# A change to a kernel

A Trainium2 kernel in raw Bass. Each change is traced through the code before it is run; then its result is given, and at the end why.

## The inputs

From the reference program:

~~~python
kernel_name = 'mk_xattn_ffn_d1_seqx_r8_74f95d'
~~~

The reference program's inputs, by name, type and shape:

~~~text
x: float32 [4, 256, 256]
itok_BxS_13_99985: int32 [4, 256]
ctx_2048: float32 [4, 256, 256]
L0_ffn_router_w: float32 [16, 256]
L0_ffn_e_bias: float32 [16]
L0_ffn_gate_up_proj: float32 [16, 192, 256]
L0_ffn_down_proj: float32 [16, 256, 96]
L0_ffn_shared_gate_w: float32 [96, 256]
L0_ffn_shared_up_w: float32 [96, 256]
L0_ffn_shared_down_w: float32 [256, 96]
~~~

## The kernel

This version passes the check below. Parts that the changes do not touch are left out, as marked.

~~~python
from contextlib import ExitStack
import concourse.bass as bass
from concourse import mybir
F32 = mybir.dt.float32
F32R = mybir.dt.float32r
I32 = mybir.dt.int32
U8 = mybir.dt.uint8
BF16 = mybir.dt.bfloat16
ALU = mybir.AluOpType
ACT = mybir.ActivationFunctionType
AX = mybir.AxisListType
P = 128
TOKENS = 1024
D = 256
KC = D // P
HALF = 512
HALVES = TOKENS // HALF
TT = HALF // P
E1 = 4
VOCAB = 12500
PER_EXPERT = VOCAB // E1
EPS = 1e-5
E2 = 16
TOP = 4
I = 96
CH = E2 * I // P
ITEMS = CH + 1
RW = I
SHK = P + I
SH = KC * SHK
CW = 2 * KC * P
GU = SH + CH * CW
WARM_UP = 20
LAG = 2
SENTINEL = -3.0e38
MARK = 3.0e38
STAGE = 1024
SLOTS = 4
GROUP = 32
BY_MATMUL = 2
GROUPS = BY_MATMUL * P // GROUP
SPREADS = 4
RING = HALVES * KC
NORMS = 2 * HALVES
BY_VECTOR = ((0, 2), (0, 2), (0, 1), (0, 2))
def weight_pieces():
    pieces = [("ctx", e * KC * D, KC * D) for e in range(E1)]
    pieces += [("gu", 0, SH), ("gu", SH, STAGE), ("wd0", 0, D)]
    for c in range(0, CH, STAGE // D):
        pieces += [("wd", c * D, STAGE)]
        pieces += [("gu", SH + at * CW, STAGE) for at in range(c + 2, min(c + 6, CH), STAGE // CW)]
    return pieces
def build(nc, x_d, xt_d, ids_d, ctx_d, bias_d, gu_d, wd0_d, wd_d, consts_d, out_d):
    pieces = weight_pieces()
    piece_at = {(what, at): n for n, (what, at, _) in enumerate(pieces)}
    early_pieces = 9
    with ExitStack() as ctx:
        def sb(name, shape, dt=F32):
            return ctx.enter_context(nc.sbuf_tensor(name, shape, dt))
        def sem(name):
            return ctx.enter_context(nc.semaphore(name))
# ... lines 62 to 70 left out
        consts_sb = sb("consts_sb", [P, P + E2 + GROUPS])
# ... lines 72 to 81 left out
        xn = sb("xn", [P, TT, D])
        xn_hi = sb("xn_hi", [P, HALVES, KC, HALF], F32R)
        xn_lo = sb("xn_lo", [P, HALVES, KC, HALF], F32R)
# ... lines 85 to 95 left out
        weight = sb("weight", [P, TT, E2])
        wsum = sb("wsum", [P, TT])
        wsume = sb("wsume", [P, TT])
        winv = sb("winv", [P, TT])
        comb_parts = sb("comb_parts", [P, TT, 3 * E2], F32R)
        combt = sb("combt", [P, HALF], F32R)
        comb_row = sb("comb_row", [P, HALVES, HALF])
        comb_d = nc.dram_tensor("comb_d", (HALVES, E2, HALF), F32, kind="Internal").ap()
        bank = [ctx.enter_context(nc.psum_tensor(f"bank{n}", [P, HALF], F32)) for n in range(8)]
        work = bank[0:4]
        first_ring = bank[0:4] + bank[6:8]
        acc = bank[6:8]
        x_in = [sem(f"x_in{n}") for n in range(3)]
        slot_in = [sem(f"slot_in{s}") for s in range(SLOTS)]
        ids_in, xt_in, bias_in, consts_in = sem("ids_in"), sem("xt_in"), sem("bias_in"), sem("consts_in")
        out_written = sem("out_written")
        w_hi, w_lo = sem("w_hi"), sem("w_lo")
        consts, warm_set = sem("consts"), sem("warm_set")
        spread_in = [sem(f"spread_in{s}") for s in range(SPREADS)]
        rows_out, rows_copied = [sem(f"rows_out{h}") for h in range(HALVES)], sem("rows_copied")
        combt_zero, pick_rows_set, x1_copied = sem("combt_zero"), sem("pick_rows_set"), sem("x1_copied")
        dstep = sem("dstep")
        varied, powered, shifted = sem("varied"), sem("powered"), sem("shifted")
        normed_v, normed_a = sem("normed_v"), sem("normed_a")
        x1_turned = sem("x1_turned")
        side_done = sem("side_done")
        xhi_done, xlo_done = sem("xhi_done"), sem("xlo_done")
        z_done, z_first, z_silu, h1_done = sem("z_done"), sem("z_first"), sem("z_silu"), sem("h1_done")
        h1_high = sem("h1_high")
        z_picked = sem("z_picked")
        x1_done = sem("x1_done")
        rw_done, logits_done, scored, combined, combt_done = sem("rw_done"), sem("logits_done"), sem("scored"), sem("combined"), sem("combt_done")
        gate_done, up_done, silu_done, prod_done = sem("gate_done"), sem("up_done"), sem("silu_done"), sem("prod_done")
        hid_done, hhi_done, hlo_done, down_done = sem("hid_done"), sem("hhi_done"), sem("hlo_done"), sem("down_done")
        acc_done, out_ready = sem("acc_done"), sem("out_ready")
        early = 8
        items = [(0, c) for c in range(early + 1)] + [(1, 0)]
        items += [(0, c) for c in range(early + 1, ITEMS)] + [(1, c) for c in range(1, ITEMS)]
        N = len(items)
        place = {item: g for g, item in enumerate(items)}
        side_order = [("n1", 0, 0, 4), ("n1", 0, 1, 5), ("n1", 1, 0, 4), ("n1", 1, 1, 5),
                      ("n2", 0, 0, 4), ("n2", 0, 1, 5), ("router", 0, 0, 5)]
        for g in range(1, N):
# ... lines 139 to 150 left out
        side_at = {u[:3]: n for n, u in enumerate(side_order)}
        def wait_side_read(eng, b, n):
            before = [u for u in side_order[:n] if u[3] == b]
            if not before:
                return
            what, h, k, _ = before[-1]
            if what in ("n1", "n2"):
                count = (HALVES * KC if what == "n2" else 0) + h * KC + k + 1
                eng.wait_ge(xhi_done, count)
                eng.wait_ge(xlo_done, count)
            elif what == "x1":
                eng.wait_ge(x1_copied, k + 1)
            elif what == "spread":
                eng.wait_ge(prod_done, routed(place[h, k]))
            elif what == "router":
                eng.wait_ge(scored, h + 1)
            else:
                eng.wait_ge(rows_copied, h + 1)
        ring_order = [("z", n, e) for n in range(6) for e in range(E1)]
        ring_order += [("z", 6, 0), ("z", 6, 1), ("x1", 0, 0), ("x1", 0, 1), ("z", 6, 2), ("z", 6, 3)]
        ring_order += [("z", 7, 0), ("z", 7, 1), ("gate", 0, 0), ("up", 0, 0), ("z", 7, 2), ("z", 7, 3)]
        ring_at = {u: n for n, u in enumerate(ring_order)}
        def ring_bank(what, n, e):
            return first_ring[ring_at[what, n, e] % len(first_ring)]
        def wait_ring_read(eng, what, n, e):
            at = ring_at[what, n, e] - len(first_ring)
            if at < 0:
                return
            what, n, e = ring_order[at]
            if what == "z" and e == 0:
                eng.wait_ge(z_first, n + 1)
            elif what == "z":
                eng.wait_ge(z_picked, n * (E1 - 1) + e)
            elif what == "x1":
                eng.wait_ge(normed_v, (HALVES + 1) * TT // 2)
                eng.wait_ge(normed_a, (HALVES + 1) * TT // 2)
        def side_bank(what, h, c):
            return bank[side_order[side_at[what, h, c]][3]]
        def widths(c):
            return I if c == 0 else P
        def gu_cols(c, k, up):
            if c == 0:
                at = k * SHK + up * P
                return slice(at, at + I)
            at = SH + (c - 1) * CW + (k * 2 + up) * P
            return slice(at, at + P)
        def outs(h):
            last = h == HALVES - 1
            parts = [2 if last and k == KC - 1 else 1 for k in range(KC)]
            return [(k, slice(n * HALF // parts[k], (n + 1) * HALF // parts[k])) for k in range(KC) for n in range(parts[k])]
        def parts_of_chunk(c):
            at = (c - 1) * P
            return [(max(e * I, at) - at, min((e + 1) * I, at + P) - at, e)
                    for e in range(at // I, (at + P - 1) // I + 1)]
        def by_dma(g):
            return routed(g) - 1 - BY_MATMUL
        def spread(n):
            if n % SPREADS < 2:
                return x[:, 0:TT].rearrange("p t d -> p (t d)")[:, n % SPREADS * HALF:(n % SPREADS + 1) * HALF]
            return ids[:, (n % SPREADS - 2) * HALF:(n % SPREADS - 1) * HALF].bitcast(F32)
        def gu_piece(c):
            return piece_at["gu", 0 if c == 0 else SH + (c - 1) * CW // STAGE * STAGE]
        def wd_piece(c):
            return piece_at["wd0", 0] if c == 0 else piece_at["wd", (c - 1) * D // STAGE * STAGE]
        mixes = [(layer, h, m) for layer in (1, 2) for h in range(HALVES) for m in range(KC)]
        mixed = {mix: n for n, mix in enumerate(mixes)}
        def wait_mixed(eng, n):
            layer, h, m = mixes[n]
            eng.wait_ge(h1_done if layer == 1 else x1_done, h * KC + m + 1)
        downs = [place[h, c] for h in range(HALVES) for c in range(ITEMS)]
        downs_at = {g: [g] for g in range(N)}
# ... lines 222 to 226 left out
        def routed(g):
            return sum(c > 0 for _, c in items[:g + 1])
        def wait_down(eng, g):
            h, c = items[g]
            if c == ITEMS - 1:
                eng.wait_ge(acc_done, (h + 1) * KC)
            else:
                eng.wait_ge(down_done, downs.index(g) + 1 - h)
        def gate_bank(g):
            return work[2 * ((g + 1) % 2)]
        def up_bank(g):
            return work[2 * ((g + 1) % 2) + 1]
        def piece_aps(n):
# ... lines 240 to 245 left out
            if what == "gu":
                return gu_d[:, at:at + cols], st, gu_hi[:, at:at + cols], gu_lo[:, at:at + cols]
            if what == "wd0":
                st = stage[0:I, n % SLOTS, 0:cols]
                return wd0_d, st, wd_hi[0:I, 0], wd_lo[0:I, 0]
            hi = wd_hi[:, 1:, :].rearrange("p c d -> p (c d)")[:, at:at + cols]
            lo = wd_lo[:, 1:, :].rearrange("p c d -> p (c d)")[:, at:at + cols]
            return wd_d[:, at:at + cols], st, hi, lo
        def tile_to_norm(n, t):
            if n != HALVES:
                return x[:, n % HALVES * TT + t]
            at = t % (TT // KC) * D
            return ring_bank("x1", 0, t // (TT // KC))[:, at:at + D]
        def wait_normed(eng, n, t):
            mine = t in BY_VECTOR[n]
            before = sum((u in BY_VECTOR[n]) == mine for u in range(t))
            eng.wait_ge(normed_v if mine else normed_a, n * TT // 2 + before + 1)
        block = ctx.enter_context(nc.Block())
        @block.sync
        def _(sp):
            def load_piece(n):
                if n >= SLOTS:
                    sp.wait_ge(w_hi, n - SLOTS + 1)
                    sp.wait_ge(w_lo, n - SLOTS + 1)
                dram, st, _, _ = piece_aps(n)
                sp.dma_start(st, dram).then_inc(slot_in[n % SLOTS], 16)
            sp.dma_start(x[:, 0:TT // 2], x_d[:, 0:TT // 2]).then_inc(x_in[0], 16)
            sp.dma_start(x[:, TT // 2:TT], x_d[:, TT // 2:TT]).then_inc(x_in[1], 16)
            load_piece(0)
            sp.dma_start(consts_sb[:], consts_d).then_inc(consts_in, 16)
            for n in range(1, SLOTS):
                load_piece(n)
            sp.dma_start(x[:, TT:], x_d[:, TT:]).then_inc(x_in[2], 16)
            sp.dma_start(ids[:], ids_d.partition_broadcast(P)).then_inc(ids_in, 16)
            sp.dma_start(xt[:], xt_d).then_inc(xt_in, 16)
            sp.dma_start(bias[:], bias_d.partition_broadcast(P)).then_inc(bias_in, 16)
            for n in range(SLOTS, len(pieces) - 2):
                load_piece(n)
            def write_output(h):
                for n, (k, t) in enumerate(outs(h)):
                    sp.wait_ge(out_ready, h * KC + n + 1)
                    s = slice(h * HALF + t.start, h * HALF + t.stop)
                    sp.dma_start(out_d[:, k, s], xt[:, k, s]).then_inc(out_written, 16)
            def write_rows(h):
                sp.wait_ge(rows_copied, h + 1)
                sp.dma_start(comb_d[h], comb_row[2 * E2:3 * E2, h]).then_inc(rows_out[h], 16)
                sp.wait_ge(rows_out[h], 16)
            def spread_rows(g):
                h, c = items[g]
                n = by_dma(g)
                if n >= SPREADS:
                    sp.wait_ge(prod_done, n + BY_MATMUL - SPREADS + 1)
                for first, last, e in parts_of_chunk(c):
                    sp.dma_start(spread(n)[first:last],
                                 comb_d[h, e].partition_broadcast(last - first)).then_inc(spread_in[n % SPREADS], 16)
            write_rows(0)
            for g in range(BY_MATMUL + 1, N):
                if g == place[1, 1]:
                    write_rows(1)
                if items[g][1] > 0:
                    spread_rows(g)
                if g in (4, 6):
                    load_piece(len(pieces) - 2 + (g == 6))
                if g == place[1, SPREADS]:
                    write_output(0)
            write_output(1)
            sp.wait_ge(out_written, 16 * sum(len(outs(h)) for h in range(HALVES)))
        @block.gpsimd
        def _(pool):
            nc.gpsimd.memset(warm[:], 0.0).then_inc(warm_set, 1)
            nc.gpsimd.memset(power[:], -0.5).then_inc(consts, 1)
            nc.gpsimd.memset(biased[:, :, E2:], SENTINEL).then_inc(consts, 1)
            pool.wait_ge(consts, 2)
            def low_part(n):
                pool.wait_ge(w_hi, n + 1)
                pool.wait_ge(slot_in[n % SLOTS], 16 * (n // SLOTS + 1))
                _, st, hi, lo = piece_aps(n)
                if pieces[n][2] < STAGE:
                    nc.gpsimd.tensor_tensor(lo, st, hi.bitcast(F32), ALU.subtract).then_inc(w_lo, 1)
                    return
                for part in range(2):
                    s = slice(part * STAGE // 2, (part + 1) * STAGE // 2)
                    ins = nc.gpsimd.tensor_tensor(lo[:, s], st[:, s], hi[:, s].bitcast(F32), ALU.subtract)
                ins.then_inc(w_lo, 1)
            def rstd_of(n, count, cols=slice(0, TT)):
                pool.wait_ge(varied, count)
                nc.gpsimd.tensor_tensor(rstd[:, n, cols], vareps[:, n, cols], power[:, cols], ALU.pow).then_inc(powered, 1)
            nc.gpsimd.memset(combt[:].bitcast(F32), 0.0).then_inc(combt_zero, 1)
            rstd_of(0, 1, slice(0, TT // 2))
            rstd_of(0, 2, slice(TT // 2, TT))
            for n in range(E1):
                low_part(n)
            rstd_of(1, 3)
            pool.wait_ge(consts_in, 16)
            nc.gpsimd.tensor_copy(pick_rows[:], consts_sb[:, P + E2:].unsqueeze(2).to_broadcast([P, GROUPS, GROUP])).then_inc(pick_rows_set, 1)
            for n in range(E1, early_pieces):
                low_part(n)
            rstd_of(2, 4)
            low_part(early_pieces)
            low_part(early_pieces + 1)
            rstd_of(3, 5)
            for n in range(early_pieces + 2, len(pieces)):
                low_part(n)
        @block.scalar
        def _(act):
            def high_part(n):
                act.wait_ge(slot_in[n % SLOTS], 16 * (n // SLOTS + 1))
                _, st, hi, _ = piece_aps(n)
                nc.scalar.activation(hi, st, ACT.Copy).then_inc(w_hi, 1)
            def x_high(what, h, k):
                act.wait_ge(side_done, side_at[what, h, k] + 1)
                if what == "n2":
                    act.wait_ge(z_done, (mixed[1, h, KC - 1] + 1) * E1)
                nc.scalar.activation(xn_hi[:, h, k], side_bank(what, h, k)[:], ACT.Copy).then_inc(xhi_done, 1)
            def first_z(n):
                act.wait_ge(z_done, n * E1 + 1)
                if n >= 2:
                    wait_mixed(act, n - 2)
                nc.scalar.activation(prod[:, n % 2], ring_bank("z", n, 0)[:], ACT.Copy).then_inc(z_first, 1)
            def apply_norm(n, tiles=range(TT)):
                act.wait_ge(shifted, n + 2 if n > 0 or tiles[0] > 0 else 1)
                if n > 0:
                    what, hh = [("n1", 0), ("n1", 1), ("n2", 0)][n - 1]
                    act.wait_ge(side_done, side_at[what, hh, 1] + 1)
                for t in tiles:
                    if t not in BY_VECTOR[n]:
                        nc.scalar.activation(xn[:, t], tile_to_norm(n, t), ACT.Identity, bias=shift[:, n, t:t + 1],
                                             scale=rstd[:, n, t:t + 1]).then_inc(normed_a, 1)
            def silu_z(n):
                act.wait_ge(z_picked, (n + 1) * (E1 - 1))
                if n >= 2:
                    wait_mixed(act, n - 2)
                nc.scalar.activation(act_sb[:, n % 2], prod[:, n % 2], ACT.Silu).then_inc(z_silu, 1)
            def score(h):
                nc.scalar.preload_act_table(ACT.Sigmoid)
                act.wait_ge(side_done, side_at["router", h, 0] + 1)
                if h:
                    act.wait_ge(combined, h)
                nc.scalar.activation(scores[:].rearrange("p t e -> p (t e)"),
                                     side_bank("router", h, 0)[:, 0:TT * E2], ACT.Sigmoid).then_inc(scored, 1)
                nc.scalar.preload_act_table(ACT.Silu)
            def combine_rows(h):
                act.wait_ge(combt_zero, 1)
                act.wait_ge(side_done, side_at["combt", h, 0] + 1)
                if h == 0:
                    nc.scalar.activation(combt[0:2 * E2], side_bank("combt", h, 0)[0:2 * E2, :], ACT.Copy).then_inc(combt_done, 1)
                nc.scalar.activation(comb_row[2 * E2:3 * E2, h], side_bank("combt", h, 0)[2 * E2:3 * E2, :], ACT.Copy).then_inc(rows_copied, 1)
            def copy_x1(h):
                act.wait_ge(normed_v, HALVES * TT // 2)
                for pair in range(KC):
                    act.wait_ge(side_done, side_at["x1", h, pair] + 1)
                    at = h * TT + pair * (TT // KC)
                    nc.scalar.activation(x[:, at:at + TT // KC].rearrange("p t d -> p (t d)"),
                                         side_bank("x1", h, pair)[:], ACT.Copy).then_inc(x1_copied, 1)
            def router_logits(h):
                act.wait_ge(gate_done, place[h, 0] + 1)
                if h:
                    act.wait_ge(side_done, side_at["router", h - 1, 0] + 1)
                nc.scalar.activation(logits[RW:, :], gate_bank(place[h, 0])[RW:, :], ACT.Copy).then_inc(logits_done, 1)
            def silu_gate(g):
                w = widths(items[g][1])
                act.wait_ge(gate_done, g + 1)
                if g >= 2:
                    act.wait_ge(hid_done, g - 1)
                else:
                    act.wait_ge(h1_done, HALVES * KC)
                nc.scalar.activation(act_sb[0:w, g % 2], gate_bank(g)[0:w, :], ACT.Silu).then_inc(silu_done, 1)
            def hid_high(g):
                w = widths(items[g][1])
                act.wait_ge(hid_done, g + 1)
                if g in former:
                    wait_down(act, former[g])
                elif g < RING:
                    act.wait_ge(z_done, (mixed[2, g // KC, KC - 1] + 1) * E1)
                nc.scalar.activation(h_hi[0:w, slot[g]], hid[0:w, g % 2], ACT.Copy).then_inc(hhi_done, 1)
            nc.scalar.preload_act_table(ACT.Silu)
            apply_norm(0, range(TT // 2))
            high_part(0)
            apply_norm(0, range(TT // 2, TT))
            high_part(1)
            x_high("n1", 0, 0)
            x_high("n1", 0, 1)
            high_part(2)
            high_part(3)
            first_z(0)
            apply_norm(1)
            silu_z(0)
            first_z(1)
            x_high("n1", 1, 0)
            x_high("n1", 1, 1)
            silu_z(1)
            first_z(2)
            high_part(4)
            silu_z(2)
# ... lines 440 to 478 left out
        def _(dve):
            steps = [0]
            def step(ins):
                steps[0] += 1
                ins.then_inc(dstep, 1)
                return steps[0]
            def tile_stats(n, t):
                if n > HALVES:
                    dve.wait_ge(x1_copied, t // (TT // KC) + 1)
                elif n == HALVES:
                    dve.wait_ge(x1_turned, t // (TT // KC) + 1)
                step(nc.vector.bn_stats(stats[:, t], tile_to_norm(n, t)))
            def layer_norm_vars(n, tiles=range(TT)):
                dve.wait_ge(dstep, steps[0])
                for t in tiles:
                    step(nc.vector.bn_aggr(meanvar[:, n, t], stats[:, t]))
                dve.wait_ge(dstep, steps[0])
                s = slice(tiles[0], tiles[-1] + 1)
                nc.vector.tensor_scalar(vareps[:, n, s], meanvar[:, n, s, 1], EPS, None, ALU.add).then_inc(varied, 1)
            def layer_norm_apply(n, tiles=range(TT)):
                dve.wait_ge(powered, n + 2 if n > 0 or tiles[0] > 0 else 1)
                s = slice(tiles[0], tiles[-1] + 1)
                nc.vector.scalar_tensor_tensor(out=shift[:, n, s], in0=meanvar[:, n, s, 0], scalar=-1.0, in1=rstd[:, n, s],
                                               op0=ALU.mult, op1=ALU.mult).then_inc(shifted, 1)
                if n > 0:
                    what, hh = [("n1", 0), ("n1", 1), ("n2", 0)][n - 1]
                    dve.wait_ge(side_done, side_at[what, hh, 1] + 1)
                for t in tiles:
                    if t in BY_VECTOR[n]:
                        nc.vector.tensor_scalar(xn[:, t], tile_to_norm(n, t), meanvar[:, n, t, 0:1], rstd[:, n, t:t + 1],
                                                ALU.subtract, ALU.mult).then_inc(normed_v, 1)
            def x_low(what, h, k):
                n = (HALVES * KC if what == "n2" else 0) + h * KC + k
                dve.wait_ge(xhi_done, n + 1)
                dve.wait_ge(side_done, side_at[what, h, k] + 1)
                nc.vector.tensor_tensor(xn_lo[:, h, k], side_bank(what, h, k)[:], xn_hi[:, h, k].bitcast(F32),
                                        ALU.subtract).then_inc(xlo_done, 1)
            def thresholds(h, experts=range(1, E1)):
                dve.wait_ge(ids_in, 16)
                for e in experts:
                    last = step(nc.vector.tensor_scalar(beyond[:, e - 1, h * HALF:(h + 1) * HALF],
                                                        ids[:, h * HALF:(h + 1) * HALF],
                                                        float(e * PER_EXPERT), None, ALU.is_ge))
                return last
            def pick(n, masked, experts=range(1, E1)):
                h = mixes[n][1]
                dve.wait_ge(z_first, n + 1)
                dve.wait_ge(dstep, masked)
                for e in experts:
                    dve.wait_ge(z_done, n * E1 + e + 1)
                    if e > 1:
                        dve.wait_ge(z_picked, n * (E1 - 1) + e - 1)
                    nc.vector.copy_predicated(prod[:, n % 2], beyond[:, e - 1, h * HALF:(h + 1) * HALF],
                                              ring_bank("z", n, e)[:]).then_inc(z_picked, 1)
            def hidden_1(n):
                _, h, m = mixes[n]
                b = h * KC + m
                dve.wait_ge(z_silu, b + 1)
                last = step(nc.vector.tensor_tensor(hid[:, b % 2], act_sb[:, n % 2], prod[:, n % 2], ALU.mult))
                dve.wait_ge(dstep, last)
                nc.vector.tensor_scalar(h_hi[:, b], hid[:, b % 2], 1.0, None, ALU.mult).then_inc(h1_high, 1)
                dve.wait_ge(h1_high, b + 1)
                nc.vector.tensor_tensor(h_lo[:, b], hid[:, b % 2], h_hi[:, b].bitcast(F32),
                                        ALU.subtract).then_inc(h1_done, 1)
            def add_block_1(n):
                _, h, m = mixes[n]
                dve.wait_ge(xt_in, 16)
                dve.wait_ge(z_picked, (n + 1) * (E1 - 1))
                o = xt[:, m, h * HALF:(h + 1) * HALF]
                nc.vector.tensor_tensor(o, prod[:, n % 2], o, ALU.add).then_inc(x1_done, 1)
            def router_low_rows():
                n = gu_piece(0)
                dve.wait_ge(w_hi, n + 1)
                dve.wait_ge(w_lo, n + 1)
                hi, lo = (w[:, 0:SH].rearrange("p (k c) -> p k c", k=KC) for w in (gu_hi, gu_lo))
                nc.vector.tensor_copy(hi[:, :, RW + E2:RW + 2 * E2], lo[:, :, RW:RW + E2].bitcast(F32)).then_inc(rw_done, 1)
            def mark_best(h):
                dve.wait_ge(scored, h + 1)
# ... lines 557 to 569 left out
            def normalise_scores(h, marks):
                if h:
                    dve.wait_ge(side_done, side_at["combt", h - 1, 0] + 1)
                dve.wait_ge(dstep, marks)
                last = step(nc.vector.scalar_tensor_tensor(out=weight[:], in0=marked[:, :, 0:E2], scalar=MARK, in1=scores[:],
# ... lines 575 to 587 left out
                dve.wait_ge(dstep, last)
                nc.vector.tensor_tensor(low, comb, high.bitcast(F32), ALU.subtract).then_inc(combined, 1)
            def product(g):
                if items[g][1] == 0:
# ... lines 592 to 594 left out
                if n < 0:
                    dve.wait_ge(side_done, side_at["spread", *items[g]] + 1)
                    rows = side_bank("spread", *items[g])[:]
                else:
                    dve.wait_ge(spread_in[n % SPREADS], 16 * sum(
                        len(parts_of_chunk(items[m][1])) for m in range(1, g + 1)
                        if items[m][1] > 0 and by_dma(m) >= 0 and by_dma(m) % SPREADS == n % SPREADS))
                    rows = spread(n)
                if g < 2:
                    dve.wait_ge(x1_done, HALVES * KC)
                nc.vector.tensor_tensor(prod[:, g % 2], act_sb[:, g % 2], rows, ALU.mult).then_inc(prod_done, 1)
            def hidden_2(g):
                w = widths(items[g][1])
                if items[g][1] == 0:
                    dve.wait_ge(silu_done, g + 1)
                else:
                    dve.wait_ge(prod_done, routed(g))
                dve.wait_ge(up_done, g + 1)
                if g >= 2:
                    dve.wait_ge(hhi_done, g - 1)
                src = (act_sb if items[g][1] == 0 else prod)[0:w, g % 2]
                nc.vector.tensor_tensor(hid[0:w, g % 2], src, up_bank(g)[0:w, :], ALU.mult).then_inc(hid_done, 1)
            def hid_low(g):
                w = widths(items[g][1])
                dve.wait_ge(hhi_done, g + 1)
                nc.vector.tensor_tensor(h_lo[0:w, slot[g]], hid[0:w, g % 2], h_hi[0:w, slot[g]].bitcast(F32),
                                        ALU.subtract).then_inc(hlo_done, 1)
            def output(h):
                for n, (k, t) in enumerate(outs(h)):
                    dve.wait_ge(acc_done, h * KC + k + 1)
                    o = xt[:, k, h * HALF + t.start:h * HALF + t.stop]
                    nc.vector.tensor_tensor(o, acc[k][:, t], o, ALU.add).then_inc(out_ready, 1)
            for n, tiles in enumerate((range(TT // 2), range(TT // 2, TT))):
                dve.wait_ge(x_in[n], 16)
                for t in tiles:
                    tile_stats(0, t)
                layer_norm_vars(0, tiles)
            for n, tiles in enumerate((range(TT // 2), range(TT // 2, TT))):
                layer_norm_apply(0, tiles)
            x_low("n1", 0, 0)
            x_low("n1", 0, 1)
            dve.wait_ge(x_in[2], 16)
            for t in range(TT):
                tile_stats(1, t)
            layer_norm_vars(1)
            masked = [thresholds(0)]
            pick(0, masked[0], [1])
            layer_norm_apply(1)
            pick(0, masked[0], [2, 3])
            hidden_1(0)
            x_low("n1", 1, 0)
            x_low("n1", 1, 1)
            pick(1, masked[0])
            masked.append(thresholds(1))
# ... lines 649 to 696 left out
        def _(pe):
            def side_wait(what, h, c):
                u = side_at[what, h, c]
                b = side_order[u][3]
                wait_side_read(pe, b, u)
                return bank[b]
            def norm_transposes(what, n, h):
                banks = [side_wait(what, h, k) for k in range(KC)]
                for t in range(TT):
                    wait_normed(pe, n, t)
                    for k in range(KC):
                        ins = nc.tensor.transpose(banks[k][:, t * P:(t + 1) * P], xn[:, t, k * P:(k + 1) * P],
                                                  consts_sb[:, 0:P])
                        if t == TT - 1:
                            ins.then_inc(side_done, 1)
            def x1_transposes(h, pair):
                pe.wait_ge(x1_done, (h + 1) * KC)
                if h == 0:
                    wait_ring_read(pe, "x1", 0, pair)
                    b = ring_bank("x1", 0, pair)
                else:
                    b = side_wait("x1", h, pair)
                for t in range(TT // KC):
                    at = h * HALF + (pair * (TT // KC) + t) * P
                    for k in range(KC):
                        ins = nc.tensor.transpose(b[:, t * D + k * P:t * D + (k + 1) * P], xt[:, k, at:at + P],
                                                  consts_sb[:, 0:P])
                ins.then_inc(x1_turned if h == 0 else side_done, 1)
            def mix(n, between={}):
                layer, h, m = mixes[n]
                f = slice(m * P, (m + 1) * P)
                if layer == 1:
                    parts = [(xn_hi[:, h, k], xn_lo[:, h, k]) for k in range(KC)]
                else:
                    parts = [(h_hi[:, h * KC + k], h_lo[:, h * KC + k]) for k in range(KC)]
                def operands(k, low):
                    if layer == 1:
                        pe.wait_ge(xlo_done if low else xhi_done, h * KC + k + 1)
                    else:
                        pe.wait_ge(h1_done if low else h1_high, h * KC + k + 1)
                def term(e, k, a, b, start=False, stop=False):
                    return nc.tensor.matmul(ring_bank("z", n, e)[:], (ctx_hi, ctx_lo)[a][:, e, k, f], parts[k][b],
                                            start=start, stop=stop)
                for e in range(E1):
                    if n == 0:
                        pe.wait_ge(w_hi, e + 1)
                    wait_ring_read(pe, "z", n, e)
                    for k in range(KC):
                        if e == 0:
                            operands(k, False)
                        term(e, k, 0, 0, start=(k == 0))
                        if n == 0 and k == 0:
                            pe.wait_ge(w_lo, e + 1)
                        term(e, k, 1, 0)
                        if e == 0:
                            operands(k, True)
                        ins = term(e, k, 0, 1, stop=(k == KC - 1))
                    ins.then_inc(z_done, 1)
                    if e in between:
                        between[e]()
            def router(h):
                pe.wait_ge(logits_done, h + 1)
                b = side_wait("router", h, 0)
                for t in range(TT):
                    ins = nc.tensor.matmul(b[:, t * E2:(t + 1) * E2], logits[RW:, t * P:(t + 1) * P],
                                           consts_sb[RW:, P:P + E2], start=True, stop=True)
                ins.then_inc(side_done, 1)
            def combine_transposes(h):
                pe.wait_ge(combined, h + 1)
                b = side_wait("combt", h, 0)
                for t in range(TT):
                    ins = nc.tensor.transpose(b[0:3 * E2, t * P:(t + 1) * P], comb_parts[:, t].bitcast(F32), consts_sb[:, 0:P])
                ins.then_inc(side_done, 1)
            def spread_weights(g):
                h, c = items[g]
                pe.wait_ge(pick_rows_set, 1)
                pe.wait_ge(combt_done, h + 1)
                b = side_wait("spread", h, c)
                rows = pick_rows[:, (c - 1) * P // GROUP:c * P // GROUP].rearrange("p g r -> p (g r)")
                nc.tensor.matmul(b[:], rows, combt[:], start=True, stop=True).then_inc(side_done, 1)
            def gate_or_up(g, up):
                h, c = items[g]
                w = widths(c)
                if h == 0:
                    n = gu_piece(c)
                    pe.wait_ge(w_hi, n + 1)
                    pe.wait_ge(w_lo, n + 1)
                if c == 0:
                    pe.wait_ge(rw_done, 1)
                if g == 0:
                    wait_ring_read(pe, "up" if up else "gate", 0, 0)
                elif g == 1 and not up:
                    pe.wait_ge(z_first, len(mixes))
                elif g == 1:
                    pe.wait_ge(z_picked, (len(mixes) - 1) * (E1 - 1) + 1)
                elif up:
                    pe.wait_ge(hid_done, g - 1)
# ... lines 794 to 798 left out
                for k in range(KC):
# ... lines 800 to 802 left out
                    if c == 0:
                        pe.wait_ge(xhi_done, (HALVES + h) * KC + k + 1)
                        nc.tensor.matmul(out[0:rows, :], gu_hi[:, wide], xn_hi[:, h, k], start=(k == 0), stop=False)
                        nc.tensor.matmul(out[0:w, :], gu_lo[:, cols], xn_hi[:, h, k], start=False, stop=False)
                        pe.wait_ge(xlo_done, (HALVES + h) * KC + k + 1)
                    else:
                        nc.tensor.matmul(out[:], gu_lo[:, cols], xn_hi[:, h, k], start=(k == 0), stop=False)
                        nc.tensor.matmul(out[:], gu_hi[:, cols], xn_hi[:, h, k], start=False, stop=False)
                    ins = nc.tensor.matmul(out[0:rows, :], gu_hi[:, wide], xn_lo[:, h, k], start=False, stop=(k == KC - 1))
                ins.then_inc(up_done if up else gate_done, 1)
            def down(g, outputs=range(KC)):
                h, c = items[g]
                w = widths(c)
                if h == 0:
                    n = wd_piece(c)
                    pe.wait_ge(w_hi, n + 1)
                    pe.wait_ge(w_lo, n + 1)
                if g == 0:
                    pe.wait_ge(z_picked, len(mixes) * (E1 - 1))
                elif c == 0:
                    pe.wait_ge(out_ready, h * KC)
                hi, lo = h_hi[0:w, slot[g]], h_lo[0:w, slot[g]]
                for k in outputs:
                    cols = slice(k * P, (k + 1) * P)
                    pe.wait_ge(hhi_done, g + 1)
                    nc.tensor.matmul(acc[k][:], wd_lo[0:w, c, cols], hi, start=(c == 0), stop=False)
                    nc.tensor.matmul(acc[k][:], wd_hi[0:w, c, cols], hi, start=False, stop=False)
                    pe.wait_ge(hlo_done, g + 1)
                    ins = nc.tensor.matmul(acc[k][:], wd_hi[0:w, c, cols], lo, start=False, stop=(c == ITEMS - 1))
                    if c == ITEMS - 1:
                        ins.then_inc(acc_done, 1)
                if c < ITEMS - 1 and KC - 1 in outputs:
                    ins.then_inc(down_done, 1)
            pe.wait_ge(warm_set, 1)
            for _ in range(WARM_UP):
                nc.tensor.matmul(bank[7][:], warm[:, 0:P], warm[:], start=True, stop=True)
            pe.wait_ge(consts_in, 16)
            norm_transposes("n1", 0, 0)
            mix(0)
            mix(1, {1: lambda: norm_transposes("n1", 1, 1)})
            for n in range(2, 6):
                mix(n)
            mix(6, {1: lambda: (x1_transposes(0, 0), x1_transposes(0, 1))})
            mix(7, {0: lambda: norm_transposes("n2", 2, 0),
                    1: lambda: (gate_or_up(0, False), gate_or_up(0, True), router(0))})
            for g in range(1, N):
                gate_or_up(g, False)
                if g == 1:
                    combine_transposes(0)
                gate_or_up(g, True)
                if g <= BY_MATMUL:
                    spread_weights(g)
# ... lines 855 to 869 left out
def kernel(**inputs):
# ... lines 871 to 877 left out
    def feature_major(*mats):
        return np.stack([m.T.reshape(KC, P, m.shape[0]).transpose(1, 0, 2) for m in mats], axis=2)
# ... lines 880 to 886 left out
    arrays = {
# ... lines 888 to 895 left out
        "consts_d": np.concatenate([np.eye(P), np.tile(np.eye(E2), (P // E2, 1)), chosen], axis=1).astype(np.float32),
# ... lines 897 to 899 left out
    aps = [nc.dram_tensor(k, v.shape, mybir.dt.from_np(v.dtype), kind="ExternalInput").ap() for k, v in arrays.items()]
    out = nc.dram_tensor("out_d", (P, KC, TOKENS), F32, kind="ExternalOutput").ap()
# ... lines 902 to 906 left out
~~~

## The check

Each version is built for the chip and then run in the instruction-level simulator with its race detector on. The run must end, and the outputs must be finite and agree with the reference within bounds. A version can fail by a data race, a semaphore race, a deadlock, NaN or inf, wrong values, a read of memory that it has not written, or a refusal by the build. The simulator fills memory that was never written with NaN and refuses most reads of bytes that still belong to an earlier tile. The race detector takes semaphore waits and drains, with what follows from them, as order. Queue order serves between TensorE's matmuls and transposes, except in the row-tile case below; on another engine it does not order a compute instruction's write after an earlier compute instruction's read, whatever the distance. It also counts as data races, when nothing orders them, two engines on one PSUM bank and 32-partition quadrant, reads included; two matmuls from different row tiles of one tiling mode into one bank and quadrant; and two Pool instructions in which different Q7 cores both read or both write the same 16 partitions, the cores being counted from each operand's start partition. A wait on an engine's compute instruction covers its earlier compute instructions. Most reads of SBUF or PSUM bytes last written under another tensor's name are refused, padding included.

## Change 1, to the kernel above

~~~diff
--- before.py
+++ after.py
@@ -42,7 +42,9 @@
 SPREADS = 4
 RING = HALVES * KC
 NORMS = 2 * HALVES
-BY_VECTOR = ((0, 2), (0, 2), (0, 1), (0, 2))
+FIRST_TILES = 3
+PAIR = HALF // KC
+BY_VECTOR = ((0, 2, 3), (0, 2), (0, 1), (0, 2))
 def weight_pieces():
     pieces = [("ctx", e * KC * D, KC * D) for e in range(E1)]
     pieces += [("gu", 0, SH), ("gu", SH, STAGE), ("wd0", 0, D)]
@@ -182,8 +184,8 @@
             elif what == "z":
                 eng.wait_ge(z_picked, n * (E1 - 1) + e)
             elif what == "x1":
-                eng.wait_ge(normed_v, (HALVES + 1) * TT // 2)
-                eng.wait_ge(normed_a, (HALVES + 1) * TT // 2)
+                eng.wait_ge(normed_v, sum(len(BY_VECTOR[m]) for m in range(HALVES + 1)))
+                eng.wait_ge(normed_a, sum(TT - len(BY_VECTOR[m]) for m in range(HALVES + 1)))
         def side_bank(what, h, c):
             return bank[side_order[side_at[what, h, c]][3]]
         def widths(c):
@@ -259,7 +261,8 @@
         def wait_normed(eng, n, t):
             mine = t in BY_VECTOR[n]
             before = sum((u in BY_VECTOR[n]) == mine for u in range(t))
-            eng.wait_ge(normed_v if mine else normed_a, n * TT // 2 + before + 1)
+            earlier = sum((u in BY_VECTOR[m]) == mine for m in range(n) for u in range(TT))
+            eng.wait_ge(normed_v if mine else normed_a, earlier + before + 1)
         block = ctx.enter_context(nc.Block())
         @block.sync
         def _(sp):
@@ -331,8 +334,9 @@
                 pool.wait_ge(varied, count)
                 nc.gpsimd.tensor_tensor(rstd[:, n, cols], vareps[:, n, cols], power[:, cols], ALU.pow).then_inc(powered, 1)
             nc.gpsimd.memset(combt[:].bitcast(F32), 0.0).then_inc(combt_zero, 1)
-            rstd_of(0, 1, slice(0, TT // 2))
-            rstd_of(0, 2, slice(TT // 2, TT))
+            rstd_of(0, 1, slice(0, FIRST_TILES))
+            rstd_of(0, 2, slice(FIRST_TILES, TT))
+            pool.wait_ge(normed_v, len(BY_VECTOR[0]))
             for n in range(E1):
                 low_part(n)
             rstd_of(1, 3)
@@ -357,6 +361,13 @@
                 if what == "n2":
                     act.wait_ge(z_done, (mixed[1, h, KC - 1] + 1) * E1)
                 nc.scalar.activation(xn_hi[:, h, k], side_bank(what, h, k)[:], ACT.Copy).then_inc(xhi_done, 1)
+            def first_x_high():
+                act.wait_ge(side_done, side_at["n1", 0, 0] + 1)
+                nc.scalar.activation(xn_hi[:, 0, :, 0:PAIR], side_bank("n1", 0, 0)[:].rearrange("p (k c) -> p k c", k=KC), ACT.Copy)
+                act.wait_ge(side_done, side_at["n1", 0, 1] + 1)
+                for k in range(KC):
+                    nc.scalar.activation(xn_hi[:, 0, k, PAIR:], side_bank("n1", 0, 1)[:, k * PAIR:(k + 1) * PAIR],
+                                         ACT.Copy).then_inc(xhi_done, 1)
             def first_z(n):
                 act.wait_ge(z_done, n * E1 + 1)
                 if n >= 2:
@@ -391,7 +402,7 @@
                     nc.scalar.activation(combt[0:2 * E2], side_bank("combt", h, 0)[0:2 * E2, :], ACT.Copy).then_inc(combt_done, 1)
                 nc.scalar.activation(comb_row[2 * E2:3 * E2, h], side_bank("combt", h, 0)[2 * E2:3 * E2, :], ACT.Copy).then_inc(rows_copied, 1)
             def copy_x1(h):
-                act.wait_ge(normed_v, HALVES * TT // 2)
+                act.wait_ge(normed_v, sum(len(BY_VECTOR[m]) for m in range(HALVES)))
                 for pair in range(KC):
                     act.wait_ge(side_done, side_at["x1", h, pair] + 1)
                     at = h * TT + pair * (TT // KC)
@@ -419,12 +430,10 @@
                     act.wait_ge(z_done, (mixed[2, g // KC, KC - 1] + 1) * E1)
                 nc.scalar.activation(h_hi[0:w, slot[g]], hid[0:w, g % 2], ACT.Copy).then_inc(hhi_done, 1)
             nc.scalar.preload_act_table(ACT.Silu)
-            apply_norm(0, range(TT // 2))
             high_part(0)
-            apply_norm(0, range(TT // 2, TT))
+            apply_norm(0, range(FIRST_TILES))
             high_part(1)
-            x_high("n1", 0, 0)
-            x_high("n1", 0, 1)
+            first_x_high()
             high_part(2)
             high_part(3)
             first_z(0)
@@ -513,6 +522,14 @@
                 dve.wait_ge(side_done, side_at[what, h, k] + 1)
                 nc.vector.tensor_tensor(xn_lo[:, h, k], side_bank(what, h, k)[:], xn_hi[:, h, k].bitcast(F32),
                                         ALU.subtract).then_inc(xlo_done, 1)
+            def first_x_low():
+                dve.wait_ge(xhi_done, 1)
+                nc.vector.tensor_tensor(xn_lo[:, 0, :, 0:PAIR], side_bank("n1", 0, 0)[:].rearrange("p (k c) -> p k c", k=KC),
+                                        xn_hi[:, 0, :, 0:PAIR].bitcast(F32), ALU.subtract)
+                for k in range(KC):
+                    dve.wait_ge(xhi_done, k + 1)
+                    nc.vector.tensor_tensor(xn_lo[:, 0, k, PAIR:], side_bank("n1", 0, 1)[:, k * PAIR:(k + 1) * PAIR],
+                                            xn_hi[:, 0, k, PAIR:].bitcast(F32), ALU.subtract).then_inc(xlo_done, 1)
             def thresholds(h, experts=range(1, E1)):
                 dve.wait_ge(ids_in, 16)
                 for e in experts:
@@ -624,15 +641,15 @@
                     dve.wait_ge(acc_done, h * KC + k + 1)
                     o = xt[:, k, h * HALF + t.start:h * HALF + t.stop]
                     nc.vector.tensor_tensor(o, acc[k][:, t], o, ALU.add).then_inc(out_ready, 1)
-            for n, tiles in enumerate((range(TT // 2), range(TT // 2, TT))):
-                dve.wait_ge(x_in[n], 16)
-                for t in tiles:
-                    tile_stats(0, t)
-                layer_norm_vars(0, tiles)
-            for n, tiles in enumerate((range(TT // 2), range(TT // 2, TT))):
-                layer_norm_apply(0, tiles)
-            x_low("n1", 0, 0)
-            x_low("n1", 0, 1)
+            for t in range(TT):
+                dve.wait_ge(x_in[t // (TT // 2)], 16)
+                tile_stats(0, t)
+                if t == FIRST_TILES - 1:
+                    layer_norm_vars(0, range(FIRST_TILES))
+            layer_norm_vars(0, range(FIRST_TILES, TT))
+            layer_norm_apply(0, range(FIRST_TILES))
+            layer_norm_apply(0, range(FIRST_TILES, TT))
+            first_x_low()
             dve.wait_ge(x_in[2], 16)
             for t in range(TT):
                 tile_stats(1, t)
@@ -709,6 +726,16 @@
                                                   consts_sb[:, 0:P])
                         if t == TT - 1:
                             ins.then_inc(side_done, 1)
+            def first_transposes():
+                for pair in range(KC):
+                    b = side_wait("n1", 0, pair)
+                    for t in range(TT // KC):
+                        wait_normed(pe, 0, pair * (TT // KC) + t)
+                        for k in range(KC):
+                            at = k * PAIR + t * P
+                            ins = nc.tensor.transpose(b[:, at:at + P], xn[:, pair * (TT // KC) + t, k * P:(k + 1) * P],
+                                                      consts_sb[:, 0:P])
+                    ins.then_inc(side_done, 1)
             def x1_transposes(h, pair):
                 pe.wait_ge(x1_done, (h + 1) * KC)
                 if h == 0:
@@ -741,12 +768,21 @@
                     if n == 0:
                         pe.wait_ge(w_hi, e + 1)
                     wait_ring_read(pe, "z", n, e)
-                    for k in range(KC):
+                    for k in range(KC if n == 0 else 0):
                         if e == 0:
                             operands(k, False)
                         term(e, k, 0, 0, start=(k == 0))
-                        if n == 0 and k == 0:
-                            pe.wait_ge(w_lo, e + 1)
+                    for k in range(KC if n == 0 else 0):
+                        if e == 0:
+                            operands(k, True)
+                        term(e, k, 0, 1)
+                    for k in range(KC if n == 0 else 0):
+                        pe.wait_ge(w_lo, e + 1)
+                        ins = term(e, k, 1, 0, stop=(k == KC - 1))
+                    for k in range(KC if n > 0 else 0):
+                        if e == 0:
+                            operands(k, False)
+                        term(e, k, 0, 0, start=(k == 0))
                         term(e, k, 1, 0)
                         if e == 0:
                             operands(k, True)
@@ -837,7 +873,7 @@
             for _ in range(WARM_UP):
                 nc.tensor.matmul(bank[7][:], warm[:, 0:P], warm[:], start=True, stop=True)
             pe.wait_ge(consts_in, 16)
-            norm_transposes("n1", 0, 0)
+            first_transposes()
             mix(0)
             mix(1, {1: lambda: norm_transposes("n1", 1, 1)})
             for n in range(2, 6):
~~~

### Trace

1. Hunks in order.
   - `FIRST_TILES = 3`, `PAIR = 256`; `BY_VECTOR[0]` becomes `(0, 2, 3)`.
   - `wait_ring_read`, `wait_normed`, `copy_x1`: counts for `normed_v`/`normed_a` become sums.
   - Pool: `rstd_of` splits 3 + 1, plus a new wait on `normed_v`.
   - Scalar: new `first_x_high` (banks 4 and 5, `xn_hi`, `xhi_done`); start order altered.
   - Vector: new `first_x_low` (same banks, `xn_lo`, `xlo_done`); stats/apply loop rebuilt.
   - PE: `first_transposes` (banks 4, 5, `side_done`); `mix(0)` terms reordered around `w_lo`.

2. Counts of the normalisation. For n = 0 Vector does tiles 0, 2, 3 (`normed_v` 1, 2, 3) and Scalar does tile 1 (`normed_a` 1). `wait_normed(pe, 0, t)` asks v1, a1, v2, v3 for t = 0..3. For n = 1, `earlier` is 3 for Vector and 1 for Scalar, so t = 0 asks v4 and t = 1 asks a2. For n = 2 the bases are 5 and 3. The x1 ring wait becomes 3 + 2 + 2 = 7 and 1 + 2 + 2 = 5, which are the totals after n = 2. `copy_x1` asks 5, the total after n = 1. All agree.

3. Vars and apply. Stats of t = 0, 1 follow `x_in[0]`, those of t = 2, 3 follow `x_in[1]`. After t = 2, `layer_norm_vars(0, range(3))` waits `dstep` 3, aggregates three, waits again, and raises `varied` to 1. Then t = 3 gives `varied` 2. `layer_norm_apply(0, range(3))` asks `powered` 1; the second call has `tiles[0]` = 3, so it asks 2. Columns 0:3 and 3:4 of `rstd` and `vareps` are disjoint. Scalar's `apply_norm(0, range(3))` asks `shifted` 1 and handles tile 1, whose shift lies in the first group. Scalar needs no second call, since tile 3 is Vector's.

4. Does the new Pool wait close a cycle? `pool.wait_ge(normed_v, 3)` stands after both `rstd_of(0, ...)`. Vector reaches `normed_v` 3 from `powered` 2 and `x_in` alone, and those loads are issued before any `load_piece` that waits on `w_lo`. Scalar's `high_part(0)` needs only `slot_in[0]`. No cycle.

5. `first_transposes`. Pair 0 uses bank 4 (side_order entry 0): tiles 0 and 1, columns `k * 256 + t * 128`, so k = 0 fills 0:256 and k = 1 fills 256:512; `side_done` 1. Pair 1 does the same in bank 5 with tiles 2 and 3; `side_done` 2. The total of 2 matches what the old function raised. Each bank thus now holds both k for half the tokens. The rearranged read `"p (k c) -> p k c"` matches that layout, and `PAIR:` of `xn_hi` gets tiles 2 and 3.

6. `mix(0)` accumulation. Per e: hi·hi for k = 0 (start) and 1, hi·lo for k = 0, 1, then after `w_lo` lo·hi for k = 0, 1 (stop on the last). That is six terms with one start, the same sum. `xhi_done` 1 comes from Scalar's second instruction, and a wait covers the earlier uncounted one, so `xn_hi[:, 0, 0, :]` is whole. `xlo_done` 1 likewise covers Vector's first instruction. Every e of n = 0 waits `w_lo`, so n > 0 sees low parts written.

7. Are banks 4 and 5 kept between engines? Scalar issues S1, reading bank 4 after `side_done` 1; S2, reading `side_bank("n1", 0, 1)` columns 0:256, raising `xhi_done` to 1; and S3, reading the same bank 5, columns 256:512, raising it to 2. Vector issues V1 on bank 4 after `dve.wait_ge(xhi_done, 1)`; V2 on bank 5 columns 0:256 after `dve.wait_ge(xhi_done, k + 1)` with k = 0, again 1; and V3 after 2.
   V1 against S1: ordered, since S1 precedes S2. V1 against S2 and S3: different banks. PE writing bank 5 against S1 in bank 4: different banks.
   V2 against S3: both read bank 5 over all 128 partitions. V2's only wait is `xhi_done` 1, met by S2. S3 raises 2, which V2 does not wait for.

8. Could anything else order V2 and S3? S3's program order after S2 says nothing about Vector. Scalar has no wait on `xlo_done` between S2 and S3; its only waits there are those on `side_done`, already met. V1 preceding V2 on Vector adds time, not a semaphore edge. The old form gave each k its own bank: `x_low("n1", 0, 0)` read bank 4 while Scalar was in bank 5. The pair layout removes that separation. Disjoint columns do not help: the Trainium skill's PSUM page states that ScalarE reading together with VectorE on one bank and quadrant raises the collision error, even at disjoint columns.

9. Remaining places. The next `norm_transposes("n1", 1, 1)` reuses banks 4 and 5 after `xhi_done`/`xlo_done` 1 and 2; count 1 covers S1 and V1 for bank 4, count 2 covers bank 5. `layer_norm_apply(1)` overwrites `xn` after `side_done` 2, which follows all first transposes. Operands: `tensor_tensor` has a single PSUM input and an SBUF output, and the Scalar copy writes SBUF from PSUM, both allowed. Space does not grow.

10. Weighing: counts, layout, accumulation and waiting chains hold. The one fault is V2 against S3 in bank 5, unordered on every schedule because no semaphore links them, and it occurs near the start of the run. The race detector counts two engines on one bank and quadrant, reads included, so a data race is forecast; values would otherwise be right.

Verdict before the run: it fails with a data race (chance of passing: 4 in 100).

### Result

The version failed with a data race.

~~~text
PsumBankConflict: PSUM bank conflict (core 0): DVE READ(bank5) and the earlier Activation READ(bank5) both use PSUM bank 5, partitions 0-31, and nothing orders them: the earlier instruction is Activation instruction #6 and engine DVE is only synchronized with Activation instructions through #5.
Prior Instruction I-262 : ACT Activation out=[dt.float32r@xn_hi_set+768:[[2048, 128], [1, 256]]] in=[dt.float32@bank5_set+256:[[512, 128], [1, 256]], 0, 1, 0] func=ActivationFunctionType.Copy  update:S[xhi_done]++1
Current Instruction I-560 : DVE TensorTensor wait:S[xhi_done]>=1 out=[dt.float32r@xn_lo_set+256:[[2048, 128], [1, 256]]] in=[dt.float32@bank5_set:[[512, 128], [1, 256]], dt.float32@xn_hi_set+256:[[2048, 128], [1, 256]]] op=AluOpType.subtract  update:S[xlo_done]++1
~~~

## Trying a fix

Steps 7 and 8 found this fault. Activation instruction #6, I-262, is S3, which reads bank 5 from column 256; I-560 is V2, which waits for `xhi_done` at 1 and so knows Activation through #5, S2. V2 has to wait for S3, that is for count `KC`.

~~~diff
--- before.py
+++ after.py
@@ -528,5 +528,5 @@
                                         xn_hi[:, 0, :, 0:PAIR].bitcast(F32), ALU.subtract)
                 for k in range(KC):
-                    dve.wait_ge(xhi_done, k + 1)
+                    dve.wait_ge(xhi_done, KC)
                     nc.vector.tensor_tensor(xn_lo[:, 0, k, PAIR:], side_bank("n1", 0, 1)[:, k * PAIR:(k + 1) * PAIR],
                                             xn_hi[:, 0, k, PAIR:].bitcast(F32), ALU.subtract).then_inc(xlo_done, 1)
~~~

Both bank 5 reads on Vector now follow count 2, raised by S3, the last Scalar read of that bank. V1 keeps count 1, which covers S1 in bank 4. S3 needs only `side_done` 2, which never depends on `xlo_done`, so no cycle arises; the next increment of `xhi_done` is later on Scalar. The remaining risk is a second fault hidden in the reordered `mix(0)` or the left-out lines; the recounted totals make it small. Chance of passing: 92 in 100.

The patched version passed the check.

The pass confirms the cause. The patch cures the fault: V2 takes an order it lacked, V3 keeps count 2, and only the overlap of V2 with S3 is given up. V1 stays on bank 4 at count 1. "the last Scalar read of that bank" holds only until `norm_transposes("n1", 1, 1)` refills bank 5. `mix(0)` passed only together with the rest; the patched version was not run on a chip.

## Why change 1 failed

The rule, from the check and the Trainium skill's PSUM page, is that two engines may not use one bank and 32-partition quadrant unordered, reads included. Before the change each k had its own bank, so the count that ordered the data of one k also kept Vector out of the bank that Scalar read next.

A run on a chip would be at risk if the reads overlap: the PSUM page measures `PSUM_COLLISION` and wrong data for such a pair.

The trace in hindsight. The forecast was right, and steps 7 and 8 decided it. One clause of step 8 is inexact: no Scalar wait at all stands between S2 and S3, since the two `side_done` waits come before S1 and before S2; its conclusion holds. Recounted: `normed_v` 7 and `normed_a` 5 after n = 2; `copy_x1` 5; six terms per e in `mix(0)` with one start; `side_done` 2 after both pairs. The patched version keeps all of these and passes.

To carry over. When a re-layout puts into one PSUM bank data that used to lie in two, recheck each pair of accesses by two engines to one bank and 32-partition quadrant, reads included: a per-slice semaphore count that orders the data need not order the other engine's next access to the same bank and quadrant.
